# A change to a kernel

A Trainium2 kernel in raw Bass. Each change is traced through the code before it is run; then its result is given, and at the end why.

## The inputs

From the reference program:

~~~python
kernel_name = 'mk_seq_preln_d1_jaxref_r4_335a24'
~~~

The reference program's inputs, by name, type and shape:

~~~text
L0_attn_x: float32 [8, 1024, 256]
L0_attn_ln_g: float32 [256]
L0_attn_ln_b: float32 [256]
L0_attn_W_in: float32 [1024, 256]
L0_attn_conv_w: float32 [512, 4]
L0_attn_conv_b: float32 [512]
L0_attn_W_xp: float32 [48, 512]
L0_attn_W_dt: float32 [512, 16]
L0_attn_b_dt: float32 [512]
L0_attn_A_log: float32 [512, 16]
L0_attn_D: float32 [512]
L0_attn_W_out: float32 [256, 512]
L0_ffn_router_w: float32 [256, 8]
L0_ffn_router_b: float32 [8]
L0_ffn_we_gate: float32 [8, 256, 256]
L0_ffn_we_up: float32 [8, 256, 256]
L0_ffn_we_down: float32 [8, 256, 256]
~~~

## The kernel

This version passes the check below. Parts that the changes do not touch are left out, as marked.

~~~python
from contextlib import ExitStack
import numpy as np
import concourse.bass as bass
from concourse import mybir
F32 = mybir.dt.float32
U32 = mybir.dt.uint32
ALU = mybir.AluOpType
ACT = mybir.ActivationFunctionType
AX_X = mybir.AxisListType.X
P = 128
BATCH, SEQ, DM = 8, 1024, 256
DI, NS, TAPS, RANK = 512, 16, 4, 16
NE = 8
T = 512
NQ = BATCH * SEQ // T
QT = T // P
DC = DM // P
CC = DI // P
R = 4
G = NS // R
J = P // 32
UN = CC * G
EPS = 1e-5
CAP = NQ * T + P
ZERO_PAGE = NE * CAP
ROWS = ZERO_PAGE + P
RW = DM + 2
NOWHERE = 4.0 * NQ * T
LAST = 3 * NE - 2
NTH = 16
FIRST = -UN - 7
SCATTER = 8
LG, PL, WT = 2, 13, 3
NX, NY = 7, 2
# ... lines 35 to 40 stand in the diff
        self.ready = UN * (q + 1)
        self.nk = LAST if q == NQ - 1 else 2 * QT if q > 0 else 1
        self.tiles = before.tiles + before.nk if before else 0
        rows = [(k, t) for k in range(2) for t in range(QT)]
        a_slot = 2 if q >= NQ - 2 else 2
        self.scatter = {row: self.ready + SCATTER + n // a_slot for n, row in enumerate(rows)}
        self.swap = self.scatter[0, QT - 1]
        if q == NQ - 1:
            first = max(self.ready + TAIL_AT, before.at[-1] + 1)
            self.at = [first + k for k in range(self.nk)]
        elif q == NQ - 2:
# ... lines 52 to 89 left out
         3): ["D2"], (-1, 4): ["E2"], (0, 4): ["L2"], (1, 3): ["D3", "E3"], (2, 2): ["L3"], (17, 2): ["O0"],
         (18, 1): ["O1"], (20, 2): ["F0"], (20, 3): ["F1"], (21, 3): ["R0"], (24, 0): ["K0"]}
def listed(table, first, s, place):
    return [(q, k) for q in range(NQ) for k in (table if q > 0 else first).get((s - UN * q, place), [])]
def pieces(s, at, first):
# ... lines 95 to 100 stand in the diff
    return listed(TAKES, TAKES0, s, place)
TURNED, DOWN = [], []
for s in range(FIRST, TOTAL_SLOTS):
    for _ in tiles_in(s - 3, False):
        DOWN.append((s, len(TURNED)))
    for _ in tiles_in(s, False):
        TURNED.append((s, len(DOWN)))
RESULTS_BEFORE = [sum(d[0] < s for d in DOWN) for s, _ in TURNED]
TOKENS_BEFORE = [n for _, n in DOWN]
TOKENS_WITH = [sum(t[0] <= s for t in TURNED) for s, _ in DOWN]
LATE = len(TURNED)
RING = [item for s in range(FIRST, TOTAL_SLOTS) for place in range(5) for item in made_in(s, place)]
MADE = {item: k + 1 for k, item in enumerate(RING)}
TAKEN = {item: k + 1 for k, item in enumerate(RING)}
FIVE = sum(q == 0 and name[0] in "XUWPZ" or name == "D0" and q == 0 for q, name in RING)
# ... lines 116 to 124 left out
def mamba_moe(nc, x, w_in, w_xp, w_dt, w_out, w_moe, chan, a_log, ln_gb, r_w, r_b, consts, out):
    with ExitStack() as ctx:
        def sb(name, shape, dt=F32):
            return ctx.enter_context(nc.sbuf_tensor(name, shape, dt))
        def ps(name, shape):
            return ctx.enter_context(nc.psum_tensor(name, shape, F32))
        def sem(name):
            return ctx.enter_context(nc.semaphore(name))
# ... lines 133 to 140 left out
        d_conv = lies(2048, CC, TAPS, P)
# ... lines 142 to 147 left out
        REPS = 9222
        rep_all = lies(REPS, 2, 2, J * T)
        rep_dt = rep_all[:, :, 0].rearrange("p b (j t) -> p b j t", t=T)
        rep_dtu = rep_all[:, :, 1].rearrange("p b (j t) -> p b j t", t=T)
        hs = lies(REPS + 4 * J * T, 3, J, T)
        w_xp_s = sb("w_xp_s", [P, CC, RANK + 2 * NS])
        w_out_s = sb("w_out_s", [P, CC, DM])
        chan_s = sb("chan_s", [P, CC, TAPS + 3])
        a_s = sb("a_s", [P, UN, J])
# ... lines 157 to 162 left out
        before = const_s[:, P + 32:2 * P + 32]
        ones = const_s[:, 2 * P + 32 + NE:2 * P + 33 + NE].to_broadcast([P, P])
# ... lines 165 to 177 left out
        d_skip = sb("d_skip", [P, CC, P])
# ... lines 179 to 185 left out
        rst = sb("rst", [P, 2, QT, 13])
        halo = sb("halo", [P, CC, TAPS - 1])
        uc = sb("uc", [P, 2, CC, T])
        sz = sb("sz", [P, 2, CC, T])
        t_s = sb("t_s", [P, T])
# ... lines 191 to 196 stand in the diff
        ix = sb("ix", [P, QT, 8], U32)
        gap = sb("gap", [P, QT, 2])
        wv = sb("wv", [P, 2, QT])
        hot = sb("hot", [P, 2, QT, NE])
        r5 = sb("r5", [P, QT + 2, NE])
# ... lines 202 to 225 left out
        dA = ps("dA", [P, J, T])
# ... lines 227 to 230 left out
        bc_d = nc.dram_tensor("bc_d", (2 * NS, T), F32, kind="Internal").ap()
        dt_d = nc.dram_tensor("dt_d", (2, 2, CC, P, T), F32, kind="Internal").ap()
        sorted_x = nc.dram_tensor("sorted_x", (ROWS, RW), F32, kind="Internal").ap()
        s_w = sem("s_w")
        s_w2 = sem("s_w2")
        s_init = sem("s_init")
        s_diag = sem("s_diag")
        s_a = sem("s_a")
# ... lines 239 to 260 left out
        s_dtw = [sem(f"s_dtw{i}") for i in range(2)]
        s_b = [sem(f"s_brow{g}") for g in range(G)]
        s_c = [sem(f"s_crow{g}") for g in range(G)]
        s_rdt = [sem(f"s_rdt{i}") for i in range(2)]
        s_rdtu = [sem(f"s_rdtu{i}") for i in range(2)]
        s_exp = sem("s_exp")
# ... lines 267 to 277 stand in the diff
        s_x2w = sem("s_x2w")
        s_xf = sem("s_xf")
        s_lg = sem("s_lg")
        s_gap = sem("s_gap")
        s_ge = sem("s_ge")
# ... lines 283 to 286 left out
        s_past = sem("s_past")
        s_te = sem("s_te")
        s_sct = [[sem(f"s_sct{k}{i}") for i in range(2)] for k in range(2)]
        s_swap = sem("s_swap")
        s_xt = [sem(f"s_xt{i}") for i in range(NX)]
# ... lines 292 to 298 stand in the diff
        s_tg = sem("s_tg")
        s_td = sem("s_td")
        s_xv = sem("s_xv")
        s_yv = sem("s_yv")
        s_tanh = sem("s_tanh")
# ... lines 304 to 315 left out
        def wait(eng, s, value):
            if value > 0:
                eng.wait_ge(s, value)
# ... lines 319 to 328 left out
        def bank(q, name):
            k = BANK[q, name]
            return dA[:, k - 1, :] if k > 0 else ring[:, :]
        block = ctx.enter_context(nc.Block())
        @block.sync
        def _(sp):
            sp.dma_start(xs[:, 0], x_v[0]).then_inc(s_x[0], 16)
            skip = 2 * P + 32
            for dst, src in ((const_s[:, 0:skip], consts[:, 0:skip]), (const_s[:, skip:], consts[:, skip + P:]), (ln_s[:], ln_gb),
                             (chan_s[:], chan), (w_in_s[:], w_in)):
                sp.dma_start(dst, src).then_inc(s_w, 16)
            for dst, src in ((w_xp_s, w_xp), (w_dt_s, w_dt), (a_s, a_log), (w_out_s, w_out), (rw_s, r_w), (rb_s, r_b)):
                sp.dma_start(dst[:], src).then_inc(s_w2, 16)
# ... lines 342 to 346 left out
            def store_bc(q):
                wait(sp, s_ract, TAKEN[q, "P0"])
                for g in range(G):
                    wait(sp, s_b[g], 64 * q)
                    wait(sp, s_c[g], 64 * q)
                sp.dma_start(bc_d, xd[RANK:RANK + 2 * NS, :]).then_inc(s_bcw, 16)
            def load_b(q, g):
                wait(sp, s_bcw, 16 * q + 16)
                wait(sp, s_dbu, UN * q - G + g + 1)
                for r in range(R):
                    src = bc_d[R * g + r:R * g + r + 1, :].to_broadcast([32, T])
                    sp.dma_start(b_bc[32 * r:32 * r + 32, g, :], src).then_inc(s_b[g], 16)
# ... lines 359 to 374 stand in the diff
            def load_rep(q, c, part):
                used = G * (CC * q + c - 1)
                sp.wait_ge(s_dtw[c % 2], 32 * (2 * q + c // 2 + 1))
                wait(sp, s_exp, J * used)
# ... lines 379 to 386 stand in the diff
            def tile_row(eng, g, k):
                return eng.value_load(tb[0:1, g.b, k:k + 1], min_val=0, max_val=ZERO_PAGE)
            def load_tile(g, k):
                v = g.tiles + k
                if k == 0:
# ... lines 392 to 413 left out
            def no_tokens(e):
                sp.wait_ge(s_none, 2)
                if e < NE:
                    sp.wait_ge(s_pad, 1)
                    at = sp.value_load(te_pad[0:1, e:e + 1], min_val=0, max_val=ZERO_PAGE - T - P)
                    dst, n = sorted_x[bass.ds(at, T + P), :].rearrange("(k p) d -> p k d", p=P), (T + P) // P
                else:
                    dst, n = sorted_x[ZERO_PAGE:ROWS, :].rearrange("(k p) d -> p k d", p=P), 1
                sp.dma_start(dst, nothing.unsqueeze(1).to_broadcast([P, n, RW])).then_inc(s_zero, 16)
            def load_late(e):
                if e < 4:
                    sp.wait_ge(s_ring, max(MADE_ALL[NQ - 1, kind] for kind in "ZW"))
                elif e < 6:
                    sp.wait_ge(s_ring, MADE_ALL[NQ - 1, "D"])
                    sp.wait_ge(s_bcw, 16 * NQ)
                    for i in range(2):
                        sp.wait_ge(s_dtw[i], 64 * NQ)
                else:
# ... lines 432 to 438 stand in the diff
                front = 0 <= q + 1 < NQ
                for p, k in pieces(s, (-4, -1, 1, 6), (-10, -1, 3, 6)):
                    store_dt(p, k)
                if q >= 0 and front and n == 7 or s == -13:
                    store_bc(q + 1)
# ... lines 444 to 450 left out
                    load_tile(g, k)
                if q >= 0 and front and n >= 12:
                    load_b(q + 1, n - 12)
                if s == -12:
                    for g in range(G):
# ... lines 456 to 461 stand in the diff
                    load_rep(q + 1, 0, (0, 1))
                if 0 <= q < NQ and n - 1 in (0, 4, 8):
                    load_rep(q, (n - 1) // G + 1, (2, 3))
                if q >= 0 and front and n - 1 == 12 or s == -9:
                    load_rep(q + 1, 0, (2, 3))
                if n == 0 and 0 <= q < NQ:
                    load_c(q, G - 1)
                if front and n >= 13:
# ... lines 470 to 473 left out
                    for e, at in enumerate((11, 11, 12, 12, 13, 13, 14, 14, 15)):
                        if n == at:
                            no_tokens(e)
            sp.wait_ge(s_add, 16 * TILES)
            sp.wait_ge(s_x2w, 16 * NQ)
# ... lines 479 to 485 stand in the diff
                    last = pe.transpose(bank(q, f"X{c}")[:, i * P:(i + 1) * P], xn[:, i, c * P:(c + 1) * P], ident)
                last.then_inc(s_ring, 1)
            def in_proj(q, ch):
                name = f"U{ch}" if ch < CC else f"Z{ch - CC}"
                pe.wait_ge(s_ract, TAKEN_ALL[q, "X"])
# ... lines 491 to 500 left out
            def x_proj(q):
# ... lines 502 to 504 left out
                for c in range(CC):
                    last = pe.matmul(bank(q, "P0")[0:RANK + 2 * NS, :], w_xp_s[:, c, :], uc[:, q % 2, c, :], start=c == 0, stop=c == CC - 1)
# ... lines 507 to 510 left out
            def out_proj(q, a):
                pe.wait_ge(s_yg, CC * (q + 1))
                pe.wait_ge(s_xs, q + 1)
                for i in range(2 * a, 2 * a + 2):
                    for c in range(CC):
# ... lines 516 to 524 left out
            def router(q):
                pe.wait_ge(s_ract, TAKEN_ALL[q, "F"])
                pe.matmul(ring[:, 0:QT * NE].rearrange("p (i e) -> p i e", e=NE), const_s[0:1, 2 * P + 32 + NE:2 * P + 33 + NE].to_broadcast([1, P]),
                          rb_s[0:1, :].unsqueeze(1).to_broadcast([1, QT, NE]), start=True, stop=False, skip_group_check=True)
# ... lines 529 to 533 left out
            def ranks(q):
# ... lines 535 to 539 left out
                pe.matmul(rows[:, 0:n + 1], ident, r5[:, n:n + 1, :].to_broadcast([P, n + 1, NE]), start=True, stop=False, skip_group_check=True)
                pe.matmul(rows[:, n + 1:n + 2], ident, r5[:, n + 1:n + 2, :], start=False, stop=False, skip_group_check=True)
                for k in range(2):
                    pe.matmul(rows[:, 0:n], before, hot[:, k, 0:n, :], start=False, stop=False, skip_group_check=True)
                    for i in range(n):
                        later = n + 1 - i
                        last = pe.matmul(rows[:, i + 1:n + 2], ones, hot[:, k, i:i + 1, :].to_broadcast([P, later, NE]),
                                         start=False, stop=k == 1 and i == n - 1, skip_group_check=True)
                last.then_inc(s_ring, 1)
            def make(item):
# ... lines 550 to 557 left out
                if kind == "Z":
                    in_proj(q, CC + c)
# ... lines 560 to 567 left out
                if kind == "F":
                    transpose_xf(q, c)
                if kind == "R":
                    router(q)
                if kind == "K":
                    ranks(q)
# ... lines 574 to 586 stand in the diff
                last.then_inc(s_ymm, 1)
            def down(g, k):
                v = g.tiles + k
                pe.wait_ge(s_h, v + 1)
                pe.wait_ge(s_wdn[v % 2], by_parity(v))
                wait(pe, s_yv, v)
# ... lines 593 to 611 left out
                    for c in range(DC):
                        col = c * 2 * DM + f * P
                        last = pe.matmul(p_g[:, f, :], w_e[:, v % 2, col:col + P], xT[:, v % 2, c, :], start=c == 0, stop=c == DC - 1)
                last.then_inc(s_tg, 1)
            def late_transpose(g, k):
# ... lines 617 to 624 stand in the diff
                last.then_inc(s_ta, 1)
            expert = {}
            def late_gate_up(g, k):
                v = g.tiles + k
                pe.wait_ge(s_te, g.q + 1)
                e = expert[v] = pe.value_load(te[0:1, g.b, k:k + 1], min_val=0, max_val=NE - 1)
                pe.wait_ge(s_xv, v + 1)
                if v == LATE:
                    pe.wait_ge(s_yg, CC * NQ)
# ... lines 634 to 639 left out
            def late_turn(g, k):
# ... lines 641 to 643 left out
                for c in range(DC):
                    last = pe.transpose(dA[:, v % 2, c * P:(c + 1) * P], hT[:, v % 2, c, :], ident)
# ... lines 646 to 655 left out
            for s in range(FIRST, TOTAL_SLOTS):
# ... lines 657 to 664 left out
                if 0 < s <= UN * NQ:
                    weigh(s - 1)
# ... lines 667 to 677 left out
                    make(item)
                for item in made_in(s, 3):
                    make(item)
                for item in made_in(s, 4):
                    make(item)
# ... lines 683 to 695 stand in the diff
                act.activation(d_skip[:, c, :], ident, ACT.Copy, scale=chan_s[:, c, TAPS + 2:TAPS + 3]).then_inc(s_diag, 1)
            def totals(q):
                act.wait_ge(s_x[q % 3], 16 * (q // 3 + 1))
                wait(act, s_mean[0], q)
                for i in range(QT):
                    last = act.activation(xs[:, q % 3, i, :], xs[:, q % 3, i, :], ACT.Copy, accum_out=total[:, 0, i:i + 1])
                last.then_inc(s_tot, 1)
            def free(k, q):
# ... lines 704 to 708 left out
                elif q >= 2:
# ... lines 710 to 720 left out
            def norm_x(q):
                act.wait_ge(s_rs[0], q + 1)
                for i in range(QT):
                    last = act.activation(xn[:, i, :], xs[:, q % 3, i, :], ACT.Identity, scale=rst[:, 0, i, 5:6], bias=rst[:, 0, i, 7:8])
                last.then_inc(s_xn, 1)
                act.wait_ge(s_xn, q + 1)
                for i in range(QT):
                    last = act.activation(xs[:, q % 3, i, :], xs[:, q % 3, i, :], ACT.Identity, scale=rst[:, 0, i, 8:9], bias=rst[:, 0, i, 9:10])
                last.then_inc(s_xs, 1)
            def norm_x2(q):
                act.wait_ge(s_rs[1], q + 1)
                for i in range(QT):
                    last = act.activation(xf[:, q % 2, i, 0:DM], xs[:, q % 3, i, :], ACT.Identity, scale=rst[:, 1, i, 1:2], bias=rst[:, 1, i, 3:4])
                last.then_inc(s_xf, 1)
                act.wait_ge(s_tables, 5)
                act.activation(xf[:, q % 2, :, DM + 1].bitcast(U32), token[:, QT * q:QT * q + QT], ACT.Copy).then_inc(s_token, 1)
            def take_u(q, c):
                v = CC * q + c
                if v >= 2:
                    act.wait_ge(s_ring, MADE[(v - 2) // CC, f"W{(v - 2) % CC}"])
                head = zero3[:] if q % 2 == 0 else halo[:, c, :]
                act.activation(ubuf[:, c % 2, 0:TAPS - 1], head, ACT.Copy).then_inc(s_halo, 1)
                act.wait_ge(s_halo, v + 1)
                if q % 2 == 0:
                    act.activation(halo[:, c, :], bank(q, f"U{c}")[:, T - TAPS + 1:T], ACT.Copy)
                act.activation(ubuf[:, c % 2, TAPS - 1:], bank(q, f"U{c}"), ACT.Copy).then_inc(s_ract, 1)
            def take_conv(q, c):
                wait(act, s_yg, CC * (q - 2) + c + 1)
                act.activation(uc[:, q % 2, c, :], bank(q, f"W{c}"), ACT.Identity, bias=chan_s[:, c, TAPS:TAPS + 1]).then_inc(s_ract, 1)
            def take_z(q, c):
                if q >= 2:
                    act.wait_ge(s_ring, MADE_ALL[q - 2, "O"])
                act.activation(sz[:, q % 2, c, :], bank(q, f"Z{c}"), ACT.Copy).then_inc(s_ract, 1)
            def take_xd(q):
                wait(act, s_bcw, 16 * q)
                n = RANK + 2 * NS
                act.activation(xd[0:n, :], bank(q, "P0")[0:n, :], ACT.Copy).then_inc(s_ract, 1)
            def take_dt(q, c):
                wait(act, s_dtw[c % 2], 32 * (2 * q + c // 2))
                act.activation(dtub[:, c % 2, :], bank(q, f"D{c}"), ACT.Abs, bias=chan_s[:, c, TAPS + 1:TAPS + 2])
                act.activation(dtb[:, c % 2, :], bank(q, f"D{c}"), ACT.Relu, bias=chan_s[:, c, TAPS + 1:TAPS + 2]).then_inc(s_ract, 1)
            def exp_abs(q, c):
                v = CC * q + c
                act.wait_ge(s_ract, TAKEN[q, f"D{c}"])
                act.activation(dtub[:, c % 2, :], dtub[:, c % 2, :], ACT.Exp, scale=-1.0).then_inc(s_e, 1)
# ... lines 766 to 769 left out
                act.activation(t_s[:], t_s[:], ACT.Identity, bias=1.0, scale=-1.0).then_inc(s_s, 1)
            def log_one(q, c):
                act.wait_ge(s_t, CC * q + c + 1)
# ... lines 773 to 779 left out
            def take(item):
# ... lines 781 to 791 left out
                if kind == "X":
                    if q >= 1:
                        act.wait_ge(s_ring, MADE_ALL[q - 1, "Z"])
                    act.activation(xnT[:, c, :], bank(*item), ACT.Identity,
                                   scale=ln_s[:, 0, c:c + 1], bias=ln_s[:, 1, c:c + 1]).then_inc(s_ract, 1)
# ... lines 797 to 806 left out
                if kind == "O":
                    wait(act, s_mean[1], q)
                    for i in range(2):
                        last = act.activation(xs[:, q % 3, 2 * c + i, :], ring[:, i * DM:i * DM + DM], ACT.Copy,
                                              accum_out=total[:, 1, 2 * c + i:2 * c + i + 1])
                    last.then_inc(s_ract, 1)
                if kind == "F":
                    if q + 2 < NQ:
                        act.wait_ge(s_ring, MADE_ALL[q + 2, "X"])
                    act.activation(xfT[:, c, :], ring[:], ACT.Copy).then_inc(s_ract, 1)
                if kind == "R":
                    wait(act, s_lg, LG * q)
                    act.activation(lg[:], ring[:, 0:QT * NE].rearrange("p (i e) -> p i e", e=NE), ACT.Copy).then_inc(s_ract, 1)
                if kind == "K":
                    wait(act, s_state, q)
                    act.activation(r5[:], ring[:, 0:(QT + 2) * NE].rearrange("p (i e) -> p i e", e=NE), ACT.Copy).then_inc(s_ract, 1)
            def decay(u, j):
                q, n = u // UN, u % UN
                c = n // G
# ... lines 826 to 849 stand in the diff
            def second_weight(q):
                act.wait_ge(s_w12, WT * (q + 1))
                scattered_all(act, 0, q)
                act.activation(xf[:, q % 2, :, DM], wv[:, 1], ACT.Copy).then_inc(s_swap, 1)
            def take_xt(g, k):
# ... lines 855 to 857 left out
                src = dA[:, 2 + v % 2, 0:DM] if v >= LATE else p_a[:, 0:DM]
                act.activation(xT[:, v % 2], src.rearrange("p (c t) -> p c t", t=P), ACT.Copy).then_inc(s_xv, 1)
            def take_y(g, k):
# ... lines 861 to 865 left out
                act.activation(yt[:, v % NY, :], p_a[:, DM:2 * DM], ACT.Copy, scale=xt[:, v % NX, DM:DM + 1]).then_inc(s_yv, 1)
            def late_take(g, k):
# ... lines 868 to 870 left out
                act.activation(hT2[:, v % 2], dA[:, v % 2, 0:DM].rearrange("p (c t) -> p c t", t=P), ACT.Copy).then_inc(s_th, 1)
            def tanh(g, k):
# ... lines 873 to 875 left out
                act.activation(th[:, v % 2], gate(g, v), ACT.Tanh, scale=0.5).then_inc(s_tanh, 1)
            diagonals(0)
            for s in range(FIRST, TOTAL_SLOTS):
# ... lines 879 to 888 left out
                for p in ahead(s, 9, -19):
                    totals(p)
                if 0 <= s < UN * NQ and q % 2 == 0:
                    keep01(s)
                if n == 3 and 0 <= q - 1 < NQ:
# ... lines 894 to 899 stand in the diff
                    squares(0, p)
                if 0 <= s + 1 < UN * NQ:
                    decay(s + 1, 1)
                for item in taken_in(s, 1):
                    take(item)
                for item in taken_in(s, 2):
                    take(item)
# ... lines 907 to 928 stand in the diff
                    norm_x2(q - 1)
                if s in (FIRST + 3, FIRST + 4, FIRST + 5):
                    diagonals(s - FIRST - 2)
                if s == FIRST + 6:
                    decay_rates()
        @block.vector
        def _(dve):
            def tables():
                dve.wait_ge(s_w, 80)
                dve.tensor_reduce(lane[:, 0:1], before, AX_X, ALU.add).then_inc(s_tables, 1)
                dve.tensor_scalar(r5[:, QT, :], iota, float(CAP), None, ALU.mult).then_inc(s_tables, 1)
                dve.tensor_scalar(r5[:, QT + 1, :], iota, 0.0, None, ALU.mult).then_inc(s_tables, 1)
                dve.wait_ge(s_tables, 1)
                dve.tensor_scalar(lane[:, 1:2], lane[:, 0:1], -1.0, float(P - 1), ALU.mult, ALU.add).then_inc(s_tables, 1)
# ... lines 943 to 976 stand in the diff
                dve.tensor_tensor(sz[:, q % 2, c, :], yps[:], sz[:, q % 2, c, :], ALU.mult).then_inc(s_yg, 1)
            def route(q):
                count = [LG * q]
                def then(ins):
                    ins.then_inc(s_lg, 1)
                    count[0] += 1
                    dve.wait_ge(s_lg, count[0])
# ... lines 984 to 992 left out
                dve.tensor_tensor(hot[:], ix[:, :, 0:2].rearrange("p i k -> p k i").unsqueeze(3).to_broadcast([P, 2, QT, NE]),
                                  iota.unsqueeze(1).unsqueeze(1).to_broadcast([P, 2, QT, NE]), ALU.is_equal).then_inc(s_hot, 1)
            def weights(q):
                count = [WT * q]
                def then(ins):
                    ins.then_inc(s_w12, 1)
                    count[0] += 1
                    dve.wait_ge(s_w12, count[0])
# ... lines 1001 to 1003 left out
                then(dve.tensor_scalar(wv[:, 0], e, 1.0, 2.0, ALU.add, ALU.mult))
                then(dve.reciprocal(w0, wv[:, 0]))
                then(dve.tensor_tensor(wv[:, 1], w0, e, ALU.mult))
            def place(q):
                done = [PL * q]
                def step_of(ins):
                    ins.then_inc(s_place, 1)
                    done[0] += 1
                    return done[0]
# ... lines 1013 to 1019 stand in the diff
                                              rows_k[:, 0 if last else 1:NTH - 1 if last else NTH].unsqueeze(1).to_broadcast([P, NE, NTH - 1]),
                                              ALU.is_gt if last else ALU.is_ge))
                if q == NQ - 2:
                    dve.tensor_copy(te_pad[:], r5[:, QT, :]).then_inc(s_pad, 1)
                dve.wait_ge(s_place, a)
                a2 = step_of(dve.tensor_reduce(posf[:], row2[:], AX_X, ALU.add))
                dve.wait_ge(s_place, b)
                c = step_of(dve.tensor_reduce(count_e[:, 1:NE + 1], full[:, :, 1:NTH], AX_X, ALU.add))
# ... lines 1028 to 1031 left out
                e = step_of(dve.tensor_tensor_scan(upto[:], ones_e.to_broadcast([P, NE + 1]), count_e[:], 0.0, ALU.mult, ALU.add))
                dve.wait_ge(s_place, e)
                f = step_of(dve.tensor_tensor(past[:, 0:nk, 0:NE + 1], upto[:].unsqueeze(1).to_broadcast([P, nk, NE + 1]),
                                              iota_k[:, 0:nk].unsqueeze(2).to_broadcast([P, nk, NE + 1]), ALU.is_le))
                g5 = step_of(dve.scalar_tensor_tensor(base[:, 1:NE + 1], upto[:, 0:NE], -float(P), head[:], ALU.mult, ALU.add))
# ... lines 1037 to 1040 left out
                dve.tensor_reduce(tef[:, 0:nk], past[:, 0:nk, 1:NE], AX_X, ALU.add).then_inc(s_past, 1)
# ... lines 1042 to 1045 left out
                k = step_of(dve.tensor_tensor(past[:, 0:nk], past[:, 0:nk], step[:].unsqueeze(1).to_broadcast([P, nk, NE + 2]), ALU.mult))
                dve.wait_ge(s_place, j)
                dve.scalar_tensor_tensor(r5[:, QT + 1, :], taken[:], -float(P), r5[:, QT + 1, :], ALU.mult, ALU.add).then_inc(s_state, 1)
                dve.tensor_copy(te[:, g.b, 0:nk], tef[:, 0:nk])
                dve.wait_ge(s_place, k)
                m = step_of(dve.tensor_reduce(tbf[:, 0:nk], past[:, 0:nk], AX_X, ALU.add))
# ... lines 1052 to 1054 left out
            def activate(g, k):
                v = g.tiles + k
                dve.wait_ge(s_tanh, v + 1)
                dve.scalar_tensor_tensor(th[:, v % 2], th[:, v % 2], 1.0, gate(g, v), ALU.add, ALU.mult).then_inc(s_ga, 1)
# ... lines 1059 to 1061 left out
                else:
                    dve.wait_ge(s_turn, v - LATE - 1)
                dve.tensor_tensor(hT[:, v % 2], th[:, v % 2], up(g, v), ALU.mult).then_inc(s_h, 1)
            for s in range(FIRST, TOTAL_SLOTS):
                q, n = s // UN, s % UN
                unit = 0 <= s < UN * NQ
# ... lines 1068 to 1075 stand in the diff
                        place(p)
                if unit:
# ... lines 1078 to 1084 stand in the diff
                if tail and n == 0:
                    gated(q - 1, CC - 1)
                if n == 6 and tail:
# ... lines 1088 to 1093 stand in the diff
            pool.memset(base[:, NE + 1:NE + 2], float(ZERO_PAGE)).then_inc(s_init, 1)
            pool.memset(step[:, NE + 1:NE + 2], 1.0).then_inc(s_init, 1)
            pool.memset(count_e[:, 0:1], 0.0).then_inc(s_init, 1)
            pool.memset(xd[:], 0.0).then_inc(s_init, 1)
            pool.memset(nhalf[:], -0.5).then_inc(s_init, 1)
            pool.memset(eps[:], EPS).then_inc(s_init, 1)
            pool.memset(one[:], 1.0).then_inc(s_init, 1)
# ... lines 1101 to 1107 stand in the diff
                    return rst[:, k, :, i]
                def then(dst, a, b, op):
                    pool.tensor_tensor(dst, a, b, op).then_inc(s_pow[k], 1)
                    count[0] += 1
                    pool.wait_ge(s_pow[k], count[0])
                pool.wait_ge(s_sq[k], q + 1)
                wait(pool, s_xs if k == 0 else s_xf, q)
                then(col(12), square[:, k], share[:], ALU.mult)
                then(col(0), col(12), eps[:], ALU.add)
                then(col(1), col(0), nhalf[:], ALU.pow)
                if k == 1:
                    pool.tensor_tensor(col(3), col(11), col(1), ALU.mult).then_inc(s_rs[k], 1)
                    return
                then(col(9), col(11), col(1), ALU.mult)
                then(col(8), col(1), one[:], ALU.add)
                then(col(4), col(1), col(1), ALU.mult)
                then(col(6), col(4), col(12), ALU.mult)
                then(col(10), col(6), eps[:], ALU.add)
                then(col(3), col(10), nhalf[:], ALU.pow)
                pool.tensor_tensor(col(5), col(1), col(3), ALU.mult)
                pool.tensor_tensor(col(7), col(9), col(3), ALU.mult).then_inc(s_rs[k], 1)
            def mean(k, q):
# ... lines 1130 to 1134 left out
                pool.tensor_tensor(rst[:, k, :, 11], total[:, k], mshare[:], ALU.mult).then_inc(s_mean[k], 1)
            def drive(u):
                q, n = u // UN, u % UN
                c, g = n // G, n % G
                pool.wait_ge(s_rdtu[c % 2], 64 * (2 * q + c // 2 + 1))
                pool.wait_ge(s_b[g], 64 * (q + 1))
                wait(pool, s_ymm, u - 2)
                pool.tensor_tensor(hs[:, u % 3], rep_dtu[:, c % 2], b_bc[:, g, :].unsqueeze(1).to_broadcast([P, J, T]), ALU.mult).then_inc(s_dbu, 1)
# ... lines 1143 to 1152 stand in the diff
            def less_lost(q, c):
                v = CC * q + c
                pool.wait_ge(s_l, v + 1)
                pool.wait_ge(s_t, v + 1)
                pool.tensor_tensor(dtub[:, c % 2, :], dtub[:, c % 2, :], t_s[:], ALU.add).then_inc(s_sub, 1)
            def plus_relu(q, c):
                v = CC * q + c
                pool.wait_ge(s_sub, v + 1)
                pool.tensor_tensor(dtb[:, c % 2, :], dtb[:, c % 2, :], dtub[:, c % 2, :], ALU.add).then_inc(s_sp, 1)
            def dtu(q, c):
                pool.wait_ge(s_sp, CC * q + c + 1)
                pool.wait_ge(s_uc, q + 1)
                pool.tensor_tensor(dtub[:, c % 2, :], dtb[:, c % 2, :], uc[:, q % 2, c, :], ALU.mult).then_inc(s_dt, 1)
# ... lines 1166 to 1175 left out
            def add_rows(g, k):
# ... lines 1177 to 1181 left out
                pool.indirect_dma_start(out=out_rows, out_offset=bass.IndirectOffsetOnAxis(ap=number, axis=0), in_=yt[:, v % NY, :], in_offset=None,
                                        bounds_check=NQ * T - 1, oob_is_err=False, compute_op=ALU.add).then_inc(s_add, 16)
            def no_token():
                pool.wait_ge(s_ring, MADE_ALL[NQ - 2, "O"])
                pool.memset(nothing, 0.0).then_inc(s_none, 1)
                pool.wait_ge(s_none, 1)
                pool.memset(nothing[:, DM + 1:DM + 2].bitcast(U32), int(NOWHERE)).then_inc(s_none, 1)
            for s in range(FIRST, TOTAL_SLOTS):
# ... lines 1190 to 1195 stand in the diff
                    add_rows(g, k)
                for g, k in tiles_in(s - 5, True):
                    add_rows(g, k)
                for p, k, t in scattered(s):
# ... lines 1200 to 1207 stand in the diff
                    no_token()
                for p, k in pieces(s, (-8, -3, 0, 2), (-11, -1, 1, 2)):
                    less_lost(p, k)
                if n == 2 and 0 <= q - 1 < NQ:
                    mean(1, q - 1)
                for p, k in pieces(s, (-7, -2, 0, 4), (-11, -1, 1, 4)):
                    plus_relu(p, k)
                for p, k in pieces(s, (-9, -4, -1, 1), (-12, -3, 0, 1)):
# ... lines 1216 to 1221 stand in the diff
    import concourse.bacc as bacc
    from concourse.bass_utils import run_bass_kernel_spmd
    i = {k[3:]: np.asarray(v) for k, v in inputs.items()}
    def rows(a, k):
        return a.reshape(k, P, -1).transpose(1, 0, 2)
# ... lines 1227 to 1230 left out
    chan = np.concatenate([rows(i["attn_conv_w"], CC)] + [cols(i[n], CC)[:, :, None] for n in
                          ("attn_conv_b", "attn_b_dt", "attn_D")], axis=2)
    a_log = i["attn_A_log"].reshape(CC, J, 32, G, R).transpose(4, 2, 0, 3, 1).reshape(P, UN, J)
# ... lines 1234 to 1241 left out
    arrays = {
        "x": i["attn_x"],
        "w_in": rows(i["attn_W_in"].T, DC),
        "w_xp": rows(i["attn_W_xp"].T, CC),
        "w_dt": w_dt,
        "w_out": rows(i["attn_W_out"].T, CC),
# ... lines 1248 to 1265 left out
~~~

## The check

Each version is built for the chip and then run in the instruction-level simulator with its race detector on. The run must end, and the outputs must be finite and agree with the reference within bounds. A version can fail by a data race, a semaphore race, a deadlock, NaN or inf, wrong values, a read of memory that it has not written, or a refusal by the build. The simulator fills memory that was never written with NaN and refuses most reads of bytes that still belong to an earlier tile. The race detector takes semaphore waits and drains, with what follows from them, as order. Queue order serves between TensorE's matmuls and transposes, except in the row-tile case below; on another engine it does not order a compute instruction's write after an earlier compute instruction's read, whatever the distance. It also counts as data races, when nothing orders them, two engines on one PSUM bank and 32-partition quadrant, reads included; two matmuls from different row tiles of one tiling mode into one bank and quadrant; and two Pool instructions in which different Q7 cores both read or both write the same 16 partitions, the cores being counted from each operand's start partition. A wait on an engine's compute instruction covers its earlier compute instructions. Most reads of SBUF or PSUM bytes last written under another tensor's name are refused, padding included.

## Change 1, to the kernel above

~~~diff
--- before.py
+++ after.py
@@ -35,6 +35,15 @@
 LATE_FROM = UN * NQ + 1
 TILE_AT = [17, 20, 22, 24, 26, 28, 29, 31]
 TAIL_AT = 9
+NEVER = 1.0e30
+SLOWEST = -1.0e-26
+POOLED = (1, 4, 7, 10, 13)
+def pooled(u):
+    return u % UN in POOLED
+def pooled_to(u):
+    return sum(pooled(v) for v in range(u + 1))
+def kept_to(u):
+    return u + 1 - pooled_to(u)
 class Batch:
     def __init__(self, q, before):
         self.q, self.b = q, q % 3
@@ -95,6 +104,8 @@
     return [(q, c) for q in range(NQ) for c in range(CC) if s == UN * q + (at if q > 0 else first)[c]]
 def ahead(s, n, second):
     return [q for q in range(NQ) if s == (second if q == 1 else UN * (q - 2) + n)]
+def firsts(s):
+    return [(s // UN, s % UN // G)] if 0 <= s < UN * NQ and s // UN % 2 == 1 and s % G == 0 else []
 def made_in(s, place):
     return listed(MAKES, MAKES0, s, place)
 def taken_in(s, place):
@@ -191,6 +202,8 @@
         b_bc = sb("b_bc", [P, G, T])
         c_bc = sb("c_bc", [P, G, T])
         carry = sb("carry", [P, UN, J])
+        dt0 = sb("dt0", [P, 2, J, 2])
+        e0 = sb("e0", [P, G, J])
         xf = sb("xf", [P, 2, QT, RW])
         lg = sb("lg", [P, QT, NE])
         mx = sb("mx", [P, QT, 8])
@@ -267,11 +280,16 @@
         s_dbu = sem("s_dbu")
         s_scan = sem("s_scan")
         s_carry01 = sem("s_carry01")
-        s_carry2 = sem("s_carry2")
+        s_carry23 = sem("s_carry23")
+        s_m23 = sem("s_m23")
+        s_h23 = sem("s_h23")
+        s_rate = sem("s_rate")
+        s_dt0 = [sem(f"s_dt0{i}") for i in range(2)]
+        s_first = sem("s_first")
+        s_e0 = sem("s_e0")
+        s_w0 = sem("s_w0")
+        s_inject = sem("s_inject")
         s_m01 = sem("s_m01")
-        s_m2 = sem("s_m2")
-        s_h3 = sem("s_h3")
-        s_carry3 = sem("s_carry3")
         s_hp = sem("s_hp")
         s_ymm = sem("s_ymm")
         s_yg = sem("s_yg")
@@ -292,7 +310,6 @@
         s_wall = sem("s_wall")
         s_turn = sem("s_turn")
         s_th = sem("s_th")
-        s_last = sem("s_last")
         s_wgu = [sem(f"s_wgu{i}") for i in range(2)]
         s_wdn = [sem(f"s_wdn{i}") for i in range(2)]
         s_ta = sem("s_ta")
@@ -359,16 +376,17 @@
             def load_c(q, g):
                 used = UN * q - G + g + 1
                 wait(sp, s_bcw, 16 * q + 16)
-                wait(sp, s_m2, used)
-                wait(sp, s_hp, used)
-                if q % 2 == 1:
-                    sp.wait_ge(s_last, UN * (q // 2) + UN - G + g + 1)
+                wait(sp, s_m01, used)
+                wait(sp, s_m23, kept_to(used - 1))
+                wait(sp, s_hp, pooled_to(used - 1))
                 for r in range(R):
                     src = bc_d[NS + R * g + r:NS + R * g + r + 1, :].to_broadcast([32, T])
                     sp.dma_start(c_bc[32 * r:32 * r + 32, g, :], src).then_inc(s_c[g], 16)
             def store_dt(q, c):
                 wait(sp, s_rdt[c % 2], 64 * (2 * (q - 2) + c // 2 + 1))
                 wait(sp, s_rdtu[c % 2], 64 * (2 * (q - 2) + c // 2 + 1))
+                if q % 2 == 1:
+                    wait(sp, s_dt0[c % 2], 64 * (2 * (q // 2 - 1) + c // 2 + 1))
                 sp.wait_ge(s_dt, CC * q + c + 1)
                 for k, src in enumerate((dtb, dtub)):
                     sp.dma_start(dt_d[q % 2, k, c], src[:, c % 2, :]).then_inc(s_dtw[c % 2], 16)
@@ -379,8 +397,15 @@
                 wait(sp, s_dbu, used)
                 for k, (dst, s) in enumerate(((rep_dt, s_rdt), (rep_dtu, s_rdtu))):
                     src = dt_d[q % 2, k, c].rearrange("(j d) t -> d j t", j=J)
+                    skip = 1 if k == 0 else 0
                     for r in part:
-                        sp.dma_start(dst[32 * r:32 * r + 32, c % 2], src).then_inc(s[c % 2], 16)
+                        sp.dma_start(dst[32 * r:32 * r + 32, c % 2, :, skip:], src[:, :, skip:]).then_inc(s[c % 2], 16)
+            def load_first(q, c):
+                sp.wait_ge(s_dtw[c % 2], 32 * (2 * q + c // 2 + 1))
+                wait(sp, s_first, CC * (q // 2) + c - 1)
+                src = dt_d[q % 2, 0, c].rearrange("(j d) t -> d j t", j=J)
+                for r in range(R):
+                    sp.dma_start(dt0[32 * r:32 * r + 32, c % 2], src[:, :, 0:2]).then_inc(s_dt0[c % 2], 16)
             def store_x2(q):
                 wait(sp, s_ract, TAKEN_ALL[q, "O"])
                 sp.dma_start(out_v[q], xs[:, q % 3]).then_inc(s_x2w, 16)
@@ -432,7 +457,7 @@
                     sp.wait_ge(s_exp, J * (UN * NQ - G))
                     sp.wait_ge(s_dbu, UN * NQ - G)
                 sp.dma_start(arena[:, 6 * DM * e:6 * DM * (e + 1)], w_moe[e]).then_inc(s_wall, 16)
-            sp.wait_ge(s_init, 11)
+            sp.wait_ge(s_init, 12)
             sp.wait_ge(s_w2, 96)
             for s in range(FIRST, TOTAL_SLOTS):
                 q, n = s // UN, s % UN
@@ -456,6 +481,10 @@
                         load_b(0, g)
                 if q == NQ - 1 and n in (4, 5, 6, 7, 9, 10, 13, 14):
                     load_late((4, 5, 6, 7, 9, 10, 13, 14).index(n))
+                if 0 <= q < NQ and q % 2 == 1 and n in (0, 4, 8):
+                    load_first(q, n // G + 1)
+                if q >= 0 and front and q % 2 == 0 and n == 12:
+                    load_first(q + 1, 0)
                 if 0 <= q < NQ and n in (0, 4, 8):
                     load_rep(q, n // G + 1, (0, 1))
                 if q >= 0 and front and n == 12 or s == -9:
@@ -479,7 +508,7 @@
         @block.tensor
         def _(pe):
             pe.wait_ge(s_w, 80)
-            pe.wait_ge(s_init, 11)
+            pe.wait_ge(s_init, 12)
             def transpose_x(q, c):
                 pe.wait_ge(s_xn, q + 1)
                 for i in range(QT):
@@ -574,13 +603,14 @@
             def weigh(u):
                 q, n = u // UN, u % UN
                 c, g = n // G, n % G
-                if q % 2 == 0:
-                    pe.wait_ge(s_last, UN * (q // 2) + n + 1)
                 if g == 0:
                     wait(pe, s_yg, CC * q + c)
                     pe.matmul(yps[:], d_skip[:, c, :], uc[:, q % 2, c, :], start=True, stop=False, skip_group_check=True)
-                pe.wait_ge(s_m2, u + 1)
-                pe.wait_ge(s_hp, u + 1)
+                pe.wait_ge(s_m01, u + 1)
+                if pooled(u):
+                    pe.wait_ge(s_hp, pooled_to(u))
+                else:
+                    pe.wait_ge(s_m23, kept_to(u))
                 for j in range(J):
                     last = pe.matmul(yps[32 * j:32 * j + 32, :], sumsel, hs[:, u % 3, j, :],
                                      start=False, stop=g == G - 1, skip_group_check=True)
@@ -617,8 +647,9 @@
                 v = g.tiles + k
                 pe.wait_ge(s_xt[v % NX], 16 * (v // NX + 1))
                 if v == LATE:
-                    pe.wait_ge(s_m2, UN * NQ)
-                    pe.wait_ge(s_h3, UN * NQ)
+                    pe.wait_ge(s_m01, UN * NQ)
+                    pe.wait_ge(s_m23, kept_to(UN * NQ - 1))
+                    pe.wait_ge(s_h23, pooled_to(UN * NQ - 1))
                 wait(pe, s_xv, v - 1)
                 for c in range(DC):
                     last = pe.transpose(dA[:, 2 + v % 2, c * P:(c + 1) * P], xt[:, v % NX, c * P:(c + 1) * P], ident)
@@ -683,13 +714,10 @@
         @block.scalar
         def _(act):
             act.wait_ge(s_w, 80)
-            act.wait_ge(s_init, 11)
+            act.wait_ge(s_init, 12)
             def decay_rates():
                 act.wait_ge(s_w2, 96)
                 act.activation(a_s[:], a_s[:], ACT.Exp).then_inc(s_a, 1)
-                act.wait_ge(s_a, 1)
-                act.activation(a_s[:], a_s[:], ACT.Copy, scale=-1.0).then_inc(s_a, 1)
-                act.wait_ge(s_a, 2)
             def diagonals(c):
                 for k in range(TAPS):
                     act.activation(d_conv[:, c, k, :], ident, ACT.Copy, scale=chan_s[:, c, k:k + 1]).then_inc(s_diag, 1)
@@ -826,24 +854,31 @@
                 act.wait_ge(s_rdt[c % 2], 64 * (2 * q + c // 2 + 1))
                 if u == 0:
                     act.wait_ge(s_ract, TAKEN[RING[FIVE - 1]])
-                wait(act, s_m01 if j < 2 else s_m2 if j == 2 else s_h3, u)
-                if u > 0 and (u - 1) // UN % 2 == 0 and j != 3:
-                    act.wait_ge(s_carry01 if j < 2 else s_carry2, UN * ((u - 1) // UN // 2) + (u - 1) % UN + 1)
+                if u == 0:
+                    act.wait_ge(s_rate, 1)
+                if j < 2:
+                    wait(act, s_m01, u)
+                elif u > 0 and pooled(u - 1):
+                    act.wait_ge(s_h23, pooled_to(u - 1))
+                elif u > 0:
+                    act.wait_ge(s_m23, kept_to(u - 1))
+                if u > 0 and (u - 1) // UN % 2 == 0:
+                    act.wait_ge(s_carry01 if j < 2 else s_carry23, UN * ((u - 1) // UN // 2) + (u - 1) % UN + 1)
                 act.activation(dA[:, j, :], rep_dt[:, c % 2, j, :], ACT.Exp, scale=a_s[:, n, j:j + 1]).then_inc(s_exp, 1)
             def keep01(u):
                 act.wait_ge(s_m01, u + 1)
                 act.activation(carry[:, u % UN, 0:2], dA[:, 0:2, T - 1], ACT.Copy).then_inc(s_carry01, 1)
-            def keep2(u):
-                act.wait_ge(s_m2, u + 1)
-                act.activation(carry[:, u % UN, 2:3], dA[:, 2, T - 1:T], ACT.Copy).then_inc(s_carry2, 1)
-            def keep3(u):
-                q, n = u // UN, u % UN
-                count = UN * (q // 2) + n + 1
-                act.wait_ge(s_h3, u + 1)
-                act.activation(carry[:, n, 3:4], hs[:, u % 3, 3, T - 1:T], ACT.Copy).then_inc(s_carry3, 1)
-                act.wait_ge(s_carry3, count)
-                act.wait_ge(s_c[n % G], 64 * (q + 1))
-                act.activation(hs[:, u % 3, 3, T - 1:T], carry[:, n, 3:4], ACT.Copy, scale=c_bc[:, n % G, T - 1:T]).then_inc(s_last, 1)
+            def keep23(u):
+                if pooled(u):
+                    act.wait_ge(s_h23, pooled_to(u))
+                    ends = hs[:, u % 3, 2:4, T - 1]
+                else:
+                    act.wait_ge(s_m23, kept_to(u))
+                    ends = dA[:, 2:4, T - 1]
+                act.activation(carry[:, u % UN, 2:4], ends, ACT.Copy).then_inc(s_carry23, 1)
+            def first_decay(q, c):
+                act.wait_ge(s_first, CC * (q // 2) + c + 1)
+                act.activation(e0[:], e0[:], ACT.Exp).then_inc(s_e0, 1)
             def gap_exp(q):
                 act.wait_ge(s_gap, q + 1)
                 act.activation(gap[:, :, 1], gap[:, :, 0], ACT.Exp).then_inc(s_ge, 1)
@@ -894,6 +929,8 @@
                     squares(1, q - 1)
                 for g, k in tiles_in(s - 4, True):
                     take_y(g, k)
+                for p, c in firsts(s + 1):
+                    first_decay(p, c)
                 if 0 <= s + 1 < UN * NQ:
                     decay(s + 1, 0)
                 for p in ahead(s, 9, -16):
@@ -907,22 +944,19 @@
                 for p in range(NQ):
                     if s == UN * (p + 1) + 7:
                         gap_exp(p)
-                if 0 <= s + 1 < UN * NQ:
-                    decay(s + 1, 3)
                 for g, k in tiles_in(s - 3, False):
                     take_y(g, k)
                 for item in taken_in(s, 3):
                     take(item)
-                if 0 <= s < UN * NQ and q % 2 == 0:
-                    keep2(s)
                 for item in taken_in(s, 4):
                     take(item)
                 for g, k in tiles_in(s):
                     take_xt(g, k)
+                if 0 <= s < UN * NQ and q % 2 == 0:
+                    keep23(s)
                 if 0 <= s + 1 < UN * NQ:
                     decay(s + 1, 2)
-                if 0 <= s < UN * NQ and q % 2 == 0:
-                    keep3(s)
+                    decay(s + 1, 3)
                 for g, k in tiles_in(s - 1):
                     tanh(g, k)
                 if n == 3 and 0 <= q - 1 < NQ:
@@ -943,34 +977,39 @@
                 dve.wait_ge(s_tables, 4)
                 dve.tensor_scalar(token[:], rows_k, lane[:, 1:2], None, ALU.add).then_inc(s_tables, 1)
                 dve.tensor_scalar(past[:, :, NE + 1], rows_k[:, 0:LAST], 1.0, None, ALU.mult).then_inc(s_tables, 1)
-            def scan(u, j):
+            def rates():
+                dve.wait_ge(s_a, 1)
+                dve.tensor_scalar(a_s[:], a_s[:], -1.0, SLOWEST, ALU.mult, ALU.min).then_inc(s_rate, 1)
+            def add_carry(u):
                 q, n = u // UN, u % UN
-                first = q % 2 == 0
-                init = 0.0 if first else carry[:, n, j:j + 1]
-                out_ap = hs[:, u % 3, j, :] if j == 3 else dA[:, j, :]
-                dve.wait_ge(s_exp, J * u + (1, 2, 4, 3)[j])
                 dve.wait_ge(s_dbu, u + 1)
-                if not first:
-                    dve.wait_ge((s_carry01, s_carry01, s_carry2, s_carry3)[j], UN * (q // 2) + n + 1)
-                return dve.tensor_tensor_scan(out_ap, dA[:, j, :], hs[:, u % 3, j, :], init, ALU.mult, ALU.add)
-            def unit_first(u):
+                dve.wait_ge(s_w0, CC * (q // 2) + n // G + 1)
+                dve.tensor_tensor(hs[:, u % 3, :, 0], hs[:, u % 3, :, 0], carry[:, n, :], ALU.add).then_inc(s_inject, 1)
+            def scan(u, j, out):
+                q, n = u // UN, u % UN
+                dve.wait_ge(s_exp, J * u + j + 2)
+                dve.wait_ge(s_dbu, u + 1)
+                if q % 2 == 1:
+                    dve.wait_ge(s_inject, UN * (q // 2) + n + 1)
+                return dve.tensor_tensor_scan(out.rearrange("p j t -> p (j t)"), dA[:, j:j + 2].rearrange("p j t -> p (j t)"),
+                                              hs[:, u % 3, j:j + 2].rearrange("p j t -> p (j t)"), 0.0, ALU.mult, ALU.add)
+            def weigh(u, j):
                 q, n = u // UN, u % UN
                 g = n % G
-                scan(u, 0)
-                scan(u, 1).then_inc(s_scan, 1)
-                dve.wait_ge(s_scan, 2 * u + 1)
                 dve.wait_ge(s_c[g], 64 * (q + 1))
-                dve.tensor_tensor(hs[:, u % 3, 0:2], dA[:, 0:2], c_bc[:, g, :].unsqueeze(1).to_broadcast([P, 2, T]),
-                                  ALU.mult).then_inc(s_m01, 1)
-            def unit_third(u):
-                scan(u, 3).then_inc(s_h3, 1)
+                return dve.tensor_tensor(hs[:, u % 3, j:j + 2], dA[:, j:j + 2], c_bc[:, g, :].unsqueeze(1).to_broadcast([P, 2, T]), ALU.mult)
+            def unit_first(u):
+                scan(u, 0, dA[:, 0:2]).then_inc(s_scan, 1)
+                dve.wait_ge(s_scan, kept_to(u) + pooled_to(u) + kept_to(u - 1))
+                weigh(u, 0).then_inc(s_m01, 1)
             def unit_second(u):
-                scan(u, 2).then_inc(s_scan, 1)
+                if pooled(u):
+                    scan(u, 2, hs[:, u % 3, 2:4]).then_inc(s_h23, 1)
+                else:
+                    scan(u, 2, dA[:, 2:4]).then_inc(s_scan, 1)
             def unit_last(u):
-                q, n = u // UN, u % UN
-                g = n % G
-                dve.wait_ge(s_scan, 2 * u + 2)
-                dve.tensor_tensor(hs[:, u % 3, 2], dA[:, 2], c_bc[:, g, :], ALU.mult).then_inc(s_m2, 1)
+                dve.wait_ge(s_scan, u + 1 + kept_to(u))
+                weigh(u, 2).then_inc(s_m23, 1)
             def gated(q, c):
                 dve.wait_ge(s_ymm, UN * q + G * (c + 1))
                 dve.wait_ge(s_sz, q + 1)
@@ -1013,7 +1052,7 @@
                 g, last = ALL[q], q == NQ - 1
                 nk = g.nk
                 dve.wait_ge(s_ract, TAKEN[q, "K0"])
-                dve.wait_ge(s_init, 11)
+                dve.wait_ge(s_init, 12)
                 dve.wait_ge(s_tables, 6)
                 a = step_of(dve.tensor_tensor(row2[:], hot[:], r5[:, 0:QT, :].unsqueeze(1).to_broadcast([P, 2, QT, NE]), ALU.mult))
                 b = step_of(dve.tensor_tensor(full[:, :, 1:NTH], r5[:, QT + 1, :].unsqueeze(2).to_broadcast([P, NE, NTH - 1]),
@@ -1068,8 +1107,6 @@
                 tail = 0 <= q - 1 < NQ
                 if unit:
                     unit_first(s)
-                if unit:
-                    unit_third(s)
                 for p in range(NQ):
                     if s == UN * (p + 1) + 8:
                         weights(p)
@@ -1078,7 +1115,9 @@
                     unit_second(s)
                 for g, k in tiles_in(s - 2):
                     activate(g, k)
-                if unit:
+                if (s + 1) // UN % 2 == 1 and 0 <= s + 1 < UN * NQ:
+                    add_carry(s + 1)
+                if unit and not pooled(s):
                     unit_last(s)
                 if unit and n in (4, 8, 12):
                     gated(q, n // G - 1)
@@ -1088,6 +1127,8 @@
                     route(q - 1)
                 if s == FIRST + 4:
                     tables()
+                if s == FIRST + 7:
+                    rates()
         @block.gpsimd
         def _(pool):
             pool.memset(base[:, 0:1], 0.0).then_inc(s_init, 1)
@@ -1101,7 +1142,8 @@
             pool.memset(share[:], 1.0 / DM).then_inc(s_init, 1)
             pool.memset(mshare[:], -1.0 / DM).then_inc(s_init, 1)
             pool.memset(zero3[:], 0.0).then_inc(s_init, 1)
-            pool.wait_ge(s_init, 11)
+            pool.memset(rep_dt[:, :, :, 0], NEVER).then_inc(s_init, 1)
+            pool.wait_ge(s_init, 12)
             def deviation(k, q):
                 count = [(9 if k == 0 else 3) * q]
                 def col(i):
@@ -1143,10 +1185,24 @@
             def weigh(u):
                 q, n = u // UN, u % UN
                 g = n % G
-                pool.wait_ge(s_h3, u + 1)
+                pool.wait_ge(s_h23, pooled_to(u))
+                if q % 2 == 0:
+                    pool.wait_ge(s_carry23, UN * (q // 2) + n + 1)
                 pool.wait_ge(s_c[g], 64 * (q + 1))
-                end = T - 1 if q % 2 == 0 else T
-                pool.tensor_tensor(hs[:, u % 3, 3, 0:end], hs[:, u % 3, 3, 0:end], c_bc[:, g, 0:end], ALU.mult).then_inc(s_hp, 1)
+                pool.tensor_tensor(hs[:, u % 3, 2:4], hs[:, u % 3, 2:4], c_bc[:, g, :].unsqueeze(1).to_broadcast([P, 2, T]),
+                                   ALU.mult).then_inc(s_hp, 1)
+            def first_rates(q, c):
+                pool.wait_ge(s_dt0[c % 2], 64 * (2 * (q // 2) + c // 2 + 1))
+                pool.wait_ge(s_rate, 1)
+                wait(pool, s_w0, CC * (q // 2) + c)
+                pool.tensor_tensor(e0[:], a_s[:, G * c:G * c + G, :], dt0[:, c % 2, :, 0].unsqueeze(1).to_broadcast([P, G, J]),
+                                   ALU.mult).then_inc(s_first, 1)
+            def first_carry(q, c):
+                v = CC * (q // 2) + c
+                pool.wait_ge(s_e0, v + 1)
+                pool.wait_ge(s_carry01, UN * (q // 2) + G * c + G)
+                pool.wait_ge(s_carry23, UN * (q // 2) + G * c + G)
+                pool.tensor_tensor(carry[:, G * c:G * c + G, :], carry[:, G * c:G * c + G, :], e0[:], ALU.mult).then_inc(s_w0, 1)
             def round_off(q, c):
                 pool.wait_ge(s_s, CC * q + c + 1)
                 pool.tensor_tensor(t_s[:], t_s[:], dtub[:, c % 2, :], ALU.add).then_inc(s_t, 1)
@@ -1190,6 +1246,8 @@
                 q, n = s // UN, s % UN
                 if 0 <= s + 1 < UN * NQ:
                     drive(s + 1)
+                for p, c in firsts(s + 1):
+                    first_carry(p, c)
                 for p in ahead(s, 9, -19):
                     mean(0, p)
                 for g, k in tiles_in(s - 4, False):
@@ -1200,8 +1258,6 @@
                     scatter(p, k, t)
                 for p in ahead(s, 10, -16):
                     deviation(0, p)
-                if 0 <= s < UN * NQ:
-                    weigh(s)
                 if n == 3 and 0 <= q - 1 < NQ:
                     deviation(1, q - 1)
                 if s == UN * (NQ - 1) + 8:
@@ -1216,6 +1272,10 @@
                     round_off(p, k)
                 for p, k in pieces(s, (-6, -2, 0, 4), (-11, -1, 1, 4)):
                     dtu(p, k)
+                if 0 <= s < UN * NQ and pooled(s):
+                    weigh(s)
+                for p, c in firsts(s + 2):
+                    first_rates(p, c)
 def program(nc, args):
     mamba_moe(nc, *args)
 def kernel(**inputs):
~~~

### Trace

1. Hunks in order.
- Constants NEVER, SLOWEST, POOLED and counters `pooled_to`, `kept_to`; `firsts(s)`.
- Buffers `dt0` [P,2,J,2] and `e0` [P,G,J], 128 bytes per partition together.
- Semaphores: five dropped (carry2, m2, h3, carry3, last), ten added.
- sp: `load_c` waits, `store_dt` wait, `load_rep` skips column 0 of `rep_dt`, new `load_first`, s_init 12.
- pe: `weigh` and `late_transpose` waits.
- act: `decay_rates`, `decay`, `keep23`, `first_decay`, order in the slot.
- dve: `rates`, `add_carry`, joined scans over two j, `weigh`.
- pool: memset of `rep_dt[:, :, :, 0]`, `weigh` on pooled units moved late, `first_rates`, `first_carry`.

2. Algebra. `rep_dt` column 0 holds 1e30 and a_s is at most -1e-26, so the Exp argument is at most -1e4 and dA column 0 is 0. A scan over 1024 elements therefore restarts at element 512 with 0 * finite + hs. At t=0 of an even batch the state is hs0, as from a zero start. In an odd batch it must be exp(a*dt0)*carry + hs0: `first_rates`, `first_decay`, `first_carry` and `add_carry` form exactly that. With an a of, say, -16 the product is -1.6e31, still finite in fp32.

3. Does column 0 survive? `load_rep` writes `skip:` only for k=0; k=1 stays whole. Views: `rep_all` starts at 9222, b=1 at 13318, `hs` at 17414. Late weights e=6,7 cover 9216 to 12288, after `s_exp >= J*(UN*NQ-G)`, which covers the last reads of buffer 0 (c=2). Buffer 1 lies above 12288. The memset precedes `s_init` 12, awaited by sp, act and pe. The arena views in lines 142 to 147 are left out; none printed overlaps.

4. a_s. act Exp increments s_a to 1; DVE waits 1, rewrites in place, increments s_rate; `decay(0, j)` and `first_rates` wait s_rate 1. DVE reaches `rates` at slot -16, act `decay_rates` at -17, first decay at -1. Ordered.

5. s_scan. Each `unit_first` adds 1, each kept `unit_second` adds 1. Before `weigh(u, 0)` the total is u+1+kept_to(u-1); the wait is kept_to(u)+pooled_to(u)+kept_to(u-1), the same. u=0: 1. u=1 (pooled): 3, from 1+1+1. u=2: 4. `unit_last(2)` waits 3+kept_to(2)=5, increments so far 3+2=5. Correct.

6. PSUM banks. act order in slot s is now `decay(s+1,0)`, `(1)`, `(2)`, `(3)`, so exp waits 4u+2 and 4u+4 match `J*u + j + 2`. `decay(u+1,0/1)` waits s_m01 and writes banks 0,1 while DVE scans banks 2,3. `decay(u+1,2/3)` waits s_h23 for a pooled u and s_m23 otherwise. `keep01` waits s_m01, `keep23` waits s_m23; DVE returns to those banks only after later s_exp counts on act. No bank meets two engines. The Trainium skill lets Vector and Scalar read several PSUM banks in one instruction, and the scan has one PSUM input only.

7. hs of pooled units. The scan writes `hs[:, u % 3, 2:4]` in place and increments s_h23. In even batches act reads column T-1 in `keep23`; Pool overwrites it only after `s_carry23 >= UN*(q//2)+n+1`. PE waits `s_hp >= pooled_to(u)`. The next writer, `drive(u+3)`, waits s_ymm u+1. Closed.

8. carry. `first_carry(1,0)` runs in pool slot 15, waits s_carry01 and s_carry23 at 4 and e0; it touches units 0 to 3 while act writes unit 15. `add_carry(16)` waits s_w0 1, s_dbu 17; scan 16 waits s_inject 1. For batch 2, may `keep01(32)` overwrite carry before `add_carry(16)` has read it? It waits s_m01 33, a DVE instruction later than the read, and a wait covers earlier ones; the pool write precedes through s_w0. `keep23` follows s_m23 or s_h23 likewise. Batch 15 is odd and keeps nothing.

9. dt0 and dt_d. `store_dt(1,0)` is at sp slot 12, before `load_first(1,0)` in the same slot; stores of c=1,2,3 are at 15, 17, 22, loads at 16, 20, 24; users `first_rates` at pool slots 14, 18, 22, 26. Buffer reuse: c=2 waits s_first 1, c=3 waits 2, (3,0) waits 3, which is c=2 of batch 1. Counts on s_dt0[0]: 64, 128, then 192 = 64*(2+0+1). Each load starts after the former on its semaphore was awaited, so the skill's warning on two DMAs in flight sharing a semaphore (DMA: Bandwidth & Descriptors) does not bite: the four of one load are awaited as the full 64. `store_dt(3,c)` waits s_dt0 for the batch 1 load of the same c before rewriting dt_d[1].

10. e0. `first_rates(q,c)` waits `s_w0 >= CC*(q//2)+c`, so the former read by `first_carry` is over; act waits s_first, pool waits s_e0. All operands start at partition 0, so each Q7 core keeps to its own partitions.

11. c_bc. Batch 1, g=1: used=14; waits s_m01 14, s_m23 kept_to(13)=9, s_hp 5. Unit 13 is pooled, and all pooled and kept users of g=1 are covered. For batch 0 used is at most 0 and every wait is skipped. The act reads of c_bc are gone with s_last.

12. Cycle? Pool slot s: `drive(s+1)`, `first_carry`, pieces, then `weigh(s)`. DVE slot s: `add_carry(s+1)` waits `first_carry` in pool slot s, which waits act `first_decay` of slot s, placed ahead of `keep23(s)`. That act point has waited only s_m01 of s+1 from `unit_first(s)`, earlier on DVE. `keep23(s)` then waits `unit_second` or `unit_last`; pool `weigh(s)` waits `keep23(s)`, and act pieces that need pool pieces of slot s find them before `weigh`. PE `weigh(s-1)` needs pool slot s-1. sp slot 14 waits s_hp 5 from pool slot 13, whose own inputs come from sp slot 12 or earlier. No ring closes. Some act waits of left-out lines cannot be traced.

13. Late use of dA. Transposes at v == LATE wait s_m01 256, kept_to(255)=176, pooled_to(255)=80; together they cover all users of banks 2 and 3.

14. Legality. `rearrange("p j t -> p (j t)")` merges contiguous dims; Pool operands are all SBUF; the `dt0` DMA shapes are [32,J,2] on both sides. Semaphores grow by five; the total cannot be formed.

15. Weighing. No fault found in counts, order, banks or values. The riskiest new access is Pool overwriting `hs[:, u % 3, 2:4]` while act keeps its last column, closed by `pool.wait_ge(s_carry23, UN * (q // 2) + n + 1)`. What remains is the left-out lines. The forecast is that the version passes.

Verdict before the run: it passes the check (chance of passing: 86 in 100).

### Result

The version passed the check. It also gave the right result on a Trainium2 chip.

## Why change 1 passed

A near version produced NaN or inf:

~~~text
NonfiniteError: dt.float32@arena_set+9222:[[23558, 128], [1, 512]]_scaled_and_biased has 96 nonfinite elements, 0.146484375%
~~~

From that version to this one:

~~~diff
--- before.py
+++ after.py
@@ -36,6 +36,6 @@
 TILE_AT = [17, 20, 22, 24, 26, 28, 29, 31]
 TAIL_AT = 9
-NEVER = 3.0e38
-SLOWEST = -1.0e-30
+NEVER = 1.0e30
+SLOWEST = -1.0e-26
 POOLED = (1, 4, 7, 10, 13)
 def pooled(u):
@@ -1259,8 +1259,4 @@
                 for p in ahead(s, 10, -16):
                     deviation(0, p)
-                if 0 <= s < UN * NQ and pooled(s):
-                    weigh(s)
-                for p, c in firsts(s + 2):
-                    first_rates(p, c)
                 if n == 3 and 0 <= q - 1 < NQ:
                     deviation(1, q - 1)
@@ -1277,4 +1273,8 @@
                 for p, k in pieces(s, (-6, -2, 0, 4), (-11, -1, 1, 4)):
                     dtu(p, k)
+                if 0 <= s < UN * NQ and pooled(s):
+                    weigh(s)
+                for p, c in firsts(s + 2):
+                    first_rates(p, c)
 def program(nc, args):
     mamba_moe(nc, *args)
~~~

The joined scan is where this could most easily have broken. It runs over two j rows with one initial value, so dA column 0 must be exactly 0 for row j+1 to restart. The value comes from `ACT.Exp` on `rep_dt` with `scale=a_s[...]`, where column 0 holds NEVER. `load_rep` preserves it through `skip = 1 if k == 0 else 0`.

The product must be very negative yet finite. `NEVER = 1.0e30` and `SLOWEST = -1.0e-26` give at most -1e4, and a rate of, say, -16 gives -1.6e31, inside fp32.

The near version had 3.0e38, where any rate beyond about 1.13 in magnitude exceeds fp32's 3.4e38. Its message names `arena_set+9222` (REPS, the start of `rep_dt`) and the `_scaled_and_biased` value before Exp. It counts 96 of 128 x 512 elements, which fits three of the four 32-partition blocks in column 0, though the message does not say where they lie. That likely means that the rate of only one block stays finite; the rates are not printed. The repair also moves `weigh(s)` and `first_rates` to the end of the Pool slot. That move touches neither factor of the product, and no run shows what the old place alone would do.

The rule that a non-finite intermediate fails comes from the message. The Trainium skill's exp entry gives -Inf to 0, so a chip might not have suffered (not run). The real initial decay of odd batches is restored by `first_rates`, `first_decay`, `first_carry` and `add_carry`.

The trace in hindsight. The forecast was right. Step 2 decided it: "the product is -1.6e31, still finite in fp32" is the bound that the near version broke. Step 15 ranked the `hs` overwrite as riskiest instead, though that line also holds.

Step 12 is false in "has waited only s_m01 of s+1": `keep01(s)` runs only when `q % 2 == 0`, so in slots 19, 23 and 27 it is absent, and `first_decay` itself waits `s_first`. The conclusion survives. Step 6 is false for pooled units in "`keep23` waits s_m23": there it waits `s_h23` and reads `hs`, not `dA`, so the bank argument still holds. Step 11 goes too far in "every wait is skipped": the three use counts are skipped, but `load_c` still waits `s_bcw` at 16 in batch 0.

Recounted and right: 176 and 80, the wait values 3, 4, 5, the s_dt0 value 192, and a net gain of five semaphores.

Step 3 (arena views), step 12 (act waits) and step 14 (semaphore total) rested on left-out lines. The pass settles those for the build and the simulated run.

To carry over. When a sentinel is multiplied by per-partition rates before an Exp to force 0, bound the product at both ends: the slowest rate must still underflow and the fastest must stay finite in fp32, because the simulator checks the scaled input too.
